# A change to a kernel

A Trainium2 kernel in raw Bass. Each change is traced through the code before it is run; then its result is given, and at the end why.

## The inputs

From the reference program:

~~~python
kernel_name = 'mk_adj_resnorm_d4_adj_r2_85d72c'
~~~

The reference program's inputs, by name, type and shape:

~~~text
x: float32 [8, 1024, 128]
adj: float32 [1024, 1024]
L0_gnn_g_w: float32 [257]
L0_gnn_g_b: float32 []
L0_gnn_weight: float32 [128, 128]
L0_gnn_bias: float32 [128]
L1_gnn_w: float32 [128, 128]
L1_gnn_a_src: float32 [128]
L1_gnn_a_dst: float32 [128]
L2_gnn_Theta1: float32 [640, 128]
L2_gnn_bias: float32 [128]
L3_gnn_weight_1: float32 [128, 128, 7]
~~~

## The kernel

This version passes the check below. Parts that the changes do not touch are left out, as marked.

~~~python
from contextlib import ExitStack
import concourse.bass as bass
from concourse import mybir
ALU = mybir.AluOpType
ACT = mybir.ActivationFunctionType
F32 = mybir.dt.float32
F32R = mybir.dt.float32r
BF16 = mybir.dt.bfloat16
U8 = mybir.dt.uint8
P = 128
S = 2
Q4 = 4
EPS = 1e-5
SLOPE = 0.2
FAR = -1e30
def gnn_kernel(
    nc: bass.Bass,
    x: bass.AP,
    adj: bass.AP,
    g_w: bass.AP,
    g_b: bass.AP,
    w_rel: bass.AP,
# ... lines 23 to 30 left out
):
    B, N, D = x.shape
    NB = N // P
    PAIRS = B // S
    QUADS = B // Q4
    HALF = N // 2
    K_CHEB = theta.shape[0] // D
    K_CONV = w_conv.shape[2]
# ... lines 39 to 43 left out
    at_kept = nc.dram_tensor("transposed_kept", (2, NB, P, NB, P), F32, kind="Internal").ap()
    sq_kept = nc.dram_tensor("square_kept", (2, NB, P, NB, P), F32, kind="Internal").ap()
    h_kept = nc.dram_tensor("h_kept", (B, P, NB, D), F32, kind="Internal").ap()
    dst_row = nc.dram_tensor("dst_row", (B, N), F32, kind="Internal").ap()
    shift_row = nc.dram_tensor("shift_row", (B, 2, N), F32, kind="Internal").ap()
    ctx = ExitStack()
    with ctx:
        def sb(name, shape, dt=F32):
            return ctx.enter_context(nc.sbuf_tensor(name, shape, dt))
        def sem(name):
            return ctx.enter_context(nc.semaphore(name))
        def twice(name, cols):
            with ExitStack() as c:
                plain = c.enter_context(nc.sbuf_tensor(f"{name}_plain", [P, cols], F32))
            return plain, sb(name, [P, cols], F32R)
# ... lines 59 to 63 left out
        r2, r2r = twice("r2", 4 * N)
        r3, r3r = twice("r3", 4 * N)
        r4, r4r = twice("r4", 4 * N)
        r5, r5r = twice("r5", 2 * N)
        h_ext = sb("h_ext", [P, S, NB, D + 1])
# ... lines 69 to 83 left out
        s_j = sb("s_j", [P, NB, S, 1])
        x_sum = sb("x_sum", [P, S, 2])
        u_sb = sb("u_sb", [P, S])
        mix = sb("mix", [P, S, D])
        row = sb("row", [P, S, D])
# ... lines 89 to 113 left out
        RING = 5
        ring = ctx.enter_context(nc.psum_tensor("ring", [P, RING, 512], F32))
        att = ctx.enter_context(nc.psum_tensor("att", [P, 3, 512], F32))
        GROUPS = [(0, 3), (3, 3), (6, 2)]
        TILES = 4
        def pair_of(p):
            return xq[p // 2][:, :, 2 * (p % 2):2 * (p % 2) + 2, :]
        def staged(n):
            return (r3, r4)[n // 4][:, (n % 4) * N:(n % 4 + 1) * N]
        theta_all = r3[:, 0:K_CHEB * D].rearrange("p (k o) -> p k o", o=D)
        conv_all = r3[:, N:N + K_CONV * D]
        v_hi = r0r[:, 0:2 * N].rearrange("p (n s d) -> p n s d", n=NB, s=S)
        v_lo = r0r[:, 2 * N:4 * N].rearrange("p (n s d) -> p n s d", n=NB, s=S)
        mask_n = r1[:].bitcast(BF16).rearrange("p (n c) -> p n c", n=NB)
        mask_t = r2[:, 0:2 * N].bitcast(U8).rearrange("p (n c) -> p n c", n=NB)
        def dst_bc(s):
            return r2[:, (2 + s) * N:(3 + s) * N]
        def x_t0(p):
            return (r5[:] if p % 2 == 0 else r4[:, 0:2 * N]).rearrange("p (s n) -> p s n", s=S)
        x_th = r4[:, 2 * N:3 * N]
        h_stage = r4[:, 3 * N:4 * N].rearrange("p (n d) -> p n d", n=NB)
        def shift_bc(s, k):
            return r4[:, (2 * s + k) * N:(2 * s + k + 1) * N]
        def pt(g):
            return r3[:, (g % TILES) * N:(g % TILES + 1) * N]
        def block_in(jb):
            return (r5, r0)[jb % 2][:, 0:N]
        def block_lo(jb):
            return (r5r, r0r)[jb % 2][:, 0:N]
        def block_hi(jb):
            return (r5r, r0r)[jb % 2][:, N:2 * N]
        def square_out(u, k):
            return r0r[:, 2 * N + (u % 2) * N + k * HALF:2 * N + (u % 2) * N + (k + 1) * HALF]
        x_t = r5[:].rearrange("p (n s d) -> p n s d", n=NB, s=S)
        def z(k, lo):
            return (r0r, r1r)[k][:, 2 * N * lo:2 * N * lo + 2 * N].rearrange("p (n c) -> p n c", n=NB)
        def x_split(lo):
            return r2r[:, 2 * N * lo:2 * N * lo + 2 * N].rearrange("p (n s d) -> p n s d", n=NB, s=S)
        u_t = h_ext[:].rearrange("p s n c -> p (s n c)")[:, 0:2 * N].rearrange("p (s n) -> p s n", s=S)
        def zq(q, lo):
            return ((r3r, r4r), (r0r, r1r))[q][lo][:].rearrange("p (n s d) -> p n s d", n=NB, s=Q4)
        place, kinds = {}, []
        def unit(kind, *name):
            place[name] = len(kinds)
            kinds.append(kind)
        def unit_x(p, s):
            for half in range(2):
                unit("a", "x", p, s, half)
        def unit_v(p):
            for s in range(S):
                for g in range(3):
                    unit("d", "v", p, s, g)
        def unit_at(ib):
            for half in range(2):
                unit("d", "at", ib, half)
        def unit_turn(p, s):
            for half in range(2):
                unit("a", "turn", p, s, half)
        def unit_head(p, s):
            for g in range(3):
                unit("a", "head", p, s, g)
        for s in range(S):
            unit_x(0, s)
        unit_v(0)
        unit("a", "wt")
        unit("a", "u", 0)
        unit("a", "wsd")
        unit_at(0)
        unit_at(1)
        unit("d", "sum", 0)
        unit_at(2)
        unit("d", "row", 0, 0)
        unit("d", "row", 0, 1)
        for ib in range(2, NB):
            if ib + 1 < NB:
                unit_at(ib + 1)
            unit("d", "row", 0, ib)
            if ib >= NB - 3 and ib < NB - 1:
                unit_x(1, ib - (NB - 3))
# ... lines 193 to 241 left out
        order = [kinds[:u + 1].count(kinds[u]) for u in range(len(kinds))]
        SQ_TILES = {1: (0, 1), 2: (2, 3), 3: (4, 5), 4: (6, 7), 6: (8, 9), 7: (10, 11), 8: (12, 13), 9: (14, 15)}
        HOP_TILES = {0: (3, 4), 1: (5, 6), 2: (7,), 4: (8, 9), 5: (10, 11), 6: (12, 13), 7: (14, 15)}
# ... lines 245 to 255 left out
        hi_done = sem("hi_done")
        wt_done = sem("wt_done")
        wsd_done = sem("wsd_done")
        w2_ready = sem("w2_ready")
        w3_ready = sem("w3_ready")
        at_saved = sem("at_saved")
        unit_ready = sem("unit_ready")
        freed = {"a": sem("freed_by_scalar"), "d": sem("freed_by_vector")}
        v_hi_done = sem("v_hi_done")
        mv0_ready = sem("mv0_ready")
        nm0_ready = sem("nm0_ready")
        norm0_done = sem("norm0_done")
        h_saved = [sem(f"h_saved{b}") for b in range(B)]
        h_in = [sem(f"h_in{s}") for s in range(S)]
        dst_out = [sem(f"dst_out{b}") for b in range(B)]
        dst_in = [sem(f"dst_in{s}") for s in range(S)]
        shift_ready = sem("shift_ready")
        shift_out = [sem(f"shift_out{b}") for b in range(B)]
        shift_in = [sem(f"shift_in{s}") for s in range(S)]
# ... lines 275 to 305 left out
        def v_view(bank, n):
            return ring[:, bank, 0:n * (D + 2)].rearrange("p (k c) -> p k c", c=D + 2)
        @block.sync
        def _(sp):
            def load_x(p):
                for s in range(S):
                    sp.dma_start(pair_of(p)[:, :, s, :], x_v[S * p + s]).then_inc(x_in[p], 16)
            def dst_to_row(b):
                sp.wait_ge(freed["a"], order[place["head", b // S, b % S, 2]])
                sp.dma_start(dst_row[b].rearrange("(ib p) -> p ib", p=P), e_sd[:, b, :, 1],
                             allow_slow_non_contiguous=True).then_inc(dst_out[b], 16)
                if b >= S:
                    sp.dma_start(h_kept[b], h_stage).then_inc(h_saved[b], 16)
            def spread_dst(b):
                sp.wait_ge(dst_out[b], 16)
                if b >= S:
                    sp.wait_ge(shift_ready, b - S + 1)
                else:
                    sp.wait_ge(mask_made, NB)
                sp.dma_start(dst_bc(b % S), dst_row[b].partition_broadcast(P)).then_inc(dst_in[b % S], 16)
            def shift_to_row(b):
                sp.wait_ge(shift_ready, b + 1)
                for k in range(2):
                    sp.dma_start(shift_row[b, k].rearrange("(ib p) -> p ib", p=P), shift[:, b, k, :],
                                 allow_slow_non_contiguous=True).then_inc(shift_out[b], 16)
            def spread_shift(b):
                sp.wait_ge(shift_out[b], 32)
                for k in range(2):
                    sp.dma_start(shift_bc(b % S, k), shift_row[b, k].partition_broadcast(P)).then_inc(shift_in[b % S], 16)
            def load_block(jb):
                sp.dma_start(block_in(jb).rearrange("p (n c) -> p n c", n=NB), adj_c[jb]).then_inc(block_ready[jb % 2], 16)
            def next_batch(b):
                sp.wait_ge(leaky_done, NB * (b - S + 1))
                spread_shift(b)
                sp.wait_ge(tile_free, NB * (b - S + 1))
                sp.wait_ge(h_saved[b], 16)
                sp.dma_start(h_ext[:, b % S, :, 0:D], h_kept[b]).then_inc(h_in[b % S], 16)
# ... lines 343 to 402 left out
            def store(q, b0, b1):
                sp.wait_ge(normed, q * NB + b1)
                for s in range(Q4):
                    sp.dma_start(out_v[Q4 * q + s][:, b0:b1, :], xq[q][:, b0:b1, s, :]).then_inc(stored, 16)
# ... lines 407 to 411 left out
        def _(pe):
            begun = [0]
            def bank(*name):
                u = place[name]
                if u >= RING:
                    pe.wait_ge(freed[kinds[u - RING]], order[u - RING])
                return u % RING
            def ready(ins, *name):
                assert begun[0] == place[name], (name, begun[0])
                begun[0] += 1
                ins.then_inc(unit_ready, 1)
            def transposes_x(p, s):
                if s == 0:
                    pe.wait_ge(x_in[p], 32)
                for half in range(2):
                    b = bank("x", p, s, half)
                    for k in range(4):
                        last = nc.tensor.transpose(ring[:, b, k * P:(k + 1) * P],
                                                   pair_of(p)[:, half * 4 + k, s, :], ident[:])
                    ready(last, "x", p, s, half)
            def transposes_adj(ib):
                pe.wait_ge(adj_in[ib], 16)
                for half in range(2):
                    b = bank("at", ib, half)
                    for k in range(4):
                        jb = half * 4 + k
                        last = nc.tensor.transpose(ring[:, b, k * P:(k + 1) * P],
                                                   staged(ib)[:, jb * P:(jb + 1) * P], ident[:])
                    ready(last, "at", ib, half)
            def values(p):
                for s in range(S):
                    pe.wait_ge(freed["a"], order[place["x", p, s, 1]])
                    for g, (b0, n) in enumerate(GROUPS):
                        b = bank("v", p, s, g)
                        for k in range(n):
                            last = nc.tensor.matmul(v_view(b, n)[:, k, :], x_t0(p)[:, s, (b0 + k) * P:(b0 + k + 1) * P],
                                                    w0[:], start=True, stop=True)
                        ready(last, "v", p, s, g)
            def weighted_inputs(p):
                b = bank("u", p)
                pe.wait_ge(freed["d"], order[place["v", p, S - 1, 2]])
                for s in range(S):
                    for jb in range(NB):
                        last = nc.tensor.matmul(ring[:, b, s * P:(s + 1) * P], pair_of(p)[:, jb, s, :],
                                                s_j[:, jb, s, :].to_broadcast([P, P]),
                                                start=(jb == 0), stop=(jb == NB - 1))
                ready(last, "u", p)
            def sums(p):
                b = bank("sum", p)
                pe.wait_ge(freed["a"], order[place["u", p]])
                for s in range(S):
                    for half in range(2):
                        nc.tensor.matmul(ring[:, b, s * D:(s + 1) * D],
                                         x_sum[:, s, half:half + 1].to_broadcast([P, P]), w0[:, 0:D],
                                         start=(half == 0), stop=(half == 1))
                for s in range(S):
                    last = nc.tensor.matmul(ring[:, b, (S + s) * D:(S + s + 1) * D],
                                            u_sb[:, s:s + 1].to_broadcast([P, P]), w0[:, 0:D], start=True, stop=True)
                ready(last, "sum", p)
            def relation_hop(p, ib):
                if p == 0:
                    pe.wait_ge(freed["d"], order[place["at", ib, 1]])
                b = bank("row", p, ib)
                for jb in range(NB):
                    for n, (a, v) in enumerate(((at_hi, v_hi), (at_hi, v_lo), (at_lo, v_hi))):
                        nc.tensor.matmul(ring[:, b, 0:S * D], a[:, jb, ib * P:(ib + 1) * P],
                                         v[:, jb, :, :].rearrange("p s d -> p (s d)"),
                                         start=(jb == 0 and n == 0), stop=False)
            def relation_mix(p, ib):
                b = place["row", p, ib] % RING
                if ib == 0:
                    pe.wait_ge(freed["d"], order[place["sum", p]])
                for s in range(S):
                    last = nc.tensor.matmul(ring[:, b, s * D:(s + 1) * D], x_t0(p)[:, s, ib * P:(ib + 1) * P],
                                            mix[:, s, :], start=False, stop=(s == S - 1))
                ready(last, "row", p, ib)
            def turn(p, s):
                for half in range(2):
                    pe.wait_ge(norm0_done, 2 * p + half + 1)
                    b = bank("turn", p, s, half)
                    for k in range(4):
                        last = nc.tensor.transpose(ring[:, b, k * P:(k + 1) * P],
                                                   pair_of(p)[:, half * 4 + k, s, :], ident[:])
                    ready(last, "turn", p, s, half)
            def heads(p, s):
                pe.wait_ge(freed["a"], order[place["turn", p, s, 1]])
                for g, (b0, n) in enumerate(GROUPS):
                    b = bank("head", p, s, g)
                    for k in range(n):
                        last = nc.tensor.matmul(v_view(b, n)[:, k, :], x_th[:, (b0 + k) * P:(b0 + k + 1) * P],
                                                w1[:], start=True, stop=True)
                    ready(last, "head", p, s, g)
# ... lines 504 to 516 left out
            def square(u):
                jb, half = u // 2, u % 2
                if half == 0:
                    pe.wait_ge(block_lo_done, jb + 1)
                b = bank("sq", u)
                hi = block_hi(jb).rearrange("p (n c) -> p n c", n=NB)
                lo = block_lo(jb).rearrange("p (n c) -> p n c", n=NB)
                for kb in range(NB):
                    for n, (w, m) in enumerate(((hi, at_hi), (hi, at_lo), (lo, at_hi))):
                        last = nc.tensor.matmul(ring[:, b, :], w[:, kb, :], m[:, kb, half * HALF:(half + 1) * HALF],
                                                start=(kb == 0 and n == 0), stop=(kb == NB - 1 and n == 2))
                ready(last, "sq", u)
            def times_w(b, ib, w, start):
                for s in range(S):
                    last = nc.tensor.matmul(ring[:, b, s * D:(s + 1) * D], x_t[:, ib, s, :], w,
                                            start=start, stop=(start or s == S - 1))
                return last
            def cheb_transposes(p):
                pe.wait_ge(norm1_done, S * p + S)
                for t in range(NB // 2):
                    b = bank("t", p, t)
                    for k in range(2):
                        for s in range(S):
                            last = nc.tensor.transpose(ring[:, b, (k * S + s) * P:(k * S + s + 1) * P],
                                                       pair_of(p)[:, 2 * t + k, s, :], ident[:])
                    ready(last, "t", p, t)
            def cheb_first(p, ib):
                if p == 0 and ib == 0:
                    pe.wait_ge(w2_ready, 1)
                pe.wait_ge(freed["a"], order[place["t", p, ib // 2]])
                b = bank("y", p, ib)
                ready(times_w(b, ib, w2[:, 0, :], True), "y", p, ib)
            def cheb_row(p, hop, ib):
                if p == 0 and hop == 0:
                    pe.wait_ge(a_lo_done, ib + 1)
                b = bank("h", p, hop, ib)
                for jb in range(NB):
                    if ib == 0:
                        before = place["y", p, jb] if hop == 0 else place["h", p, 0, jb]
                        pe.wait_ge(freed["d"], order[before])
                    for n, (a, lo) in enumerate(((at_hi, 0), (at_hi, 1), (at_lo, 0))):
                        nc.tensor.matmul(ring[:, b, 0:S * D], a[:, jb, ib * P:(ib + 1) * P], z(hop, lo)[:, jb, :],
                                         start=(jb == 0 and n == 0), stop=False)
                ready(times_w(b, ib, w2[:, hop + 1, :], False), "h", p, hop, ib)
            def conv_transposes(p):
                pe.wait_ge(norm2_done, 2 * p + 2)
                for t in range(NB // 2):
                    b = bank("t3", p, t)
                    for k in range(2):
                        for s in range(S):
                            last = nc.tensor.transpose(ring[:, b, (k * S + s) * P:(k * S + s + 1) * P],
                                                       pair_of(p)[:, 2 * t + k, s, :], ident[:])
                    ready(last, "t3", p, t)
# ... lines 570 to 582 left out
            def conv_products(p, ib):
                if ib == 0:
                    pe.wait_ge(freed["a"], order[place["ut", p, 1, S - 1]])
                b = bank("z", p, ib)
                for s in range(S):
                    half = ring[:, b, s * 2 * D:(s + 1) * 2 * D]
                    nc.tensor.matmul(half, x_t[:, ib, s, :], w3[:, 0:2, :].rearrange("p k d -> p (k d)"),
                                     start=True, stop=False)
                    last = nc.tensor.matmul(half, u_t[:, s, ib * P:(ib + 1) * P],
                                            w3[:, 2:4, :].rearrange("p k d -> p (k d)"), start=False, stop=True)
                ready(last, "z", p, ib)
            def conv_last(q, ib):
                if q == 0:
                    pe.wait_ge(at_in[ib], 64)
                b = bank("f", q, ib)
                for jb in range(NB):
                    if ib == 0:
                        pe.wait_ge(freed["d"], order[place["z", 2 * q + 1, jb]])
                    for n, (a, lo) in enumerate(((at_hi, 0), (at_hi, 1), (at_lo, 0))):
                        last = nc.tensor.matmul(ring[:, b, :], a[:, jb, ib * P:(ib + 1) * P],
                                                zq(q, lo)[:, jb, :, :].rearrange("p s d -> p (s d)"),
                                                start=(jb == 0 and n == 0), stop=(jb == NB - 1 and n == 2))
                ready(last, "f", q, ib)
            pe.wait_ge(made, 1)
            for s in range(S):
                transposes_x(0, s)
            pe.wait_ge(w_in, 16 * 7)
            values(0)
            pe.wait_ge(att_in, 48)
            ready(nc.tensor.transpose(ring[:, bank("wt"), 0:P], w1[:, 0:D], ident[:]), "wt")
            weighted_inputs(0)
            pe.wait_ge(wt_done, 1)
            ready(nc.tensor.matmul(ring[:, bank("wsd"), 0:2], att_w_t[:], a_sd[:], start=True, stop=True), "wsd")
            transposes_adj(0)
            transposes_adj(1)
            relation_hop(0, 0)
            sums(0)
            transposes_adj(2)
            relation_hop(0, 1)
            relation_mix(0, 0)
            relation_mix(0, 1)
            for ib in range(2, NB):
                if ib + 1 < NB:
                    transposes_adj(ib + 1)
                relation_hop(0, ib)
                relation_mix(0, ib)
                if ib >= NB - 3 and ib < NB - 1:
                    transposes_x(1, ib - (NB - 3))
            for p in range(1, PAIRS):
                values(p)
                weighted_inputs(p)
                relation_hop(p, 0)
                sums(p)
                relation_hop(p, 1)
                relation_mix(p, 0)
                relation_mix(p, 1)
                for ib in range(2, NB):
                    relation_hop(p, ib)
                    relation_mix(p, ib)
                    if ib == 3:
                        turn(p - 1, 0)
# ... lines 644 to 696 left out
        def _(act):
            def copy_x(p, s):
                if p == 1 and s == 0:
                    act.wait_ge(mask_made, NB // 2 + 2)
                for half in range(2):
                    u = place["x", p, s, half]
                    act.wait_ge(unit_ready, u + 1)
                    nc.scalar.activation(x_t0(p)[:, s, half * HALF:(half + 1) * HALF], ring[:, u % RING, :], ACT.Copy,
                                         accum_out=x_sum[:, s, half:half + 1]).then_inc(freed["a"], 1)
            def value_high(p):
                for s in range(S):
                    for g, (b0, n) in enumerate(GROUPS):
                        u = place["v", p, s, g]
                        act.wait_ge(unit_ready, u + 1)
                        nc.scalar.activation(v_hi[:, b0:b0 + n, s, :], v_view(u % RING, n)[:, :, 0:D], ACT.Copy,
                                             scale=w_r[:, 0:1]).then_inc(v_hi_done, 1)
            def copy_small(to, n, *name):
                u = place[name]
                act.wait_ge(unit_ready, u + 1)
                nc.scalar.activation(to, ring[:, u % RING, 0:n], ACT.Copy).then_inc(freed["a"], 1)
            def copy_weighted(p):
                u = place["u", p]
                act.wait_ge(unit_ready, u + 1)
                nc.scalar.activation(u_sb[:], ring[:, u % RING, 0:S * P].rearrange("p (s c) -> p s c", s=S)[:, :, 0],
                                     ACT.Copy).then_inc(freed["a"], 1)
            def at_high(ib):
                for half in range(2):
                    u = place["at", ib, half]
                    act.wait_ge(unit_ready, u + 1)
                    nc.scalar.activation(at_hi[:, 4 * half:4 * half + 4, ib * P:(ib + 1) * P],
                                         ring[:, u % RING, :].rearrange("p (k c) -> p k c", k=4),
                                         ACT.Copy).then_inc(hi_done, 1)
            def save_at(ib):
                act.wait_ge(freed["d"], order[place["at", ib, 1]])
                act.dma_start(at_kept[0, ib], at_hi[:, :, ib * P:(ib + 1) * P].bitcast(F32)).then_inc(at_saved, 16)
                act.dma_start(at_kept[1, ib], at_lo[:, :, ib * P:(ib + 1) * P].bitcast(F32)).then_inc(at_saved, 16)
            def norm0(p, half):
                act.wait_ge(nm0_ready, 2 * p + half + 1)
                for ib in range(4 * half, 4 * half + 4):
                    for s in range(S):
                        blk = pair_of(p)[:, ib, s, :]
                        last = nc.scalar.activation(blk, blk, ACT.Identity, bias=nm0[:, ib, s:s + 1],
                                                    scale=rs0[:, ib, s:s + 1])
                last.then_inc(norm0_done, 1)
            def copy_turn(p, s):
                if p == 0 and s == 0:
                    act.wait_ge(mask_made, NB)
                for half in range(2):
                    u = place["turn", p, s, half]
                    act.wait_ge(unit_ready, u + 1)
                    nc.scalar.activation(x_th[:, half * HALF:(half + 1) * HALF], ring[:, u % RING, :],
                                         ACT.Copy).then_inc(freed["a"], 1)
            def copy_heads(p, s):
                b = S * p + s
                if b > S:
                    act.wait_ge(h_saved[b - 1], 16)
                for g, (b0, n) in enumerate(GROUPS):
                    u = place["head", p, s, g]
                    act.wait_ge(unit_ready, u + 1)
                    src = v_view(u % RING, n)
                    to = h_ext[:, s, b0:b0 + n, 0:D] if p == 0 else h_stage[:, b0:b0 + n, :]
                    nc.scalar.activation(to, src[:, :, 0:D], ACT.Copy)
                    nc.scalar.activation(e_sd[:, b, b0:b0 + n, :], src[:, :, D:D + 2], ACT.Copy).then_inc(freed["a"], 1)
            def expo(g):
                b, jb = g // NB, g % NB
                act.wait_ge(masked, g + 1)
                nc.scalar.activation(pt(g), pt(g), ACT.Exp, bias=e_d2[:, b, jb:jb + 1]).then_inc(exp_done, 1)
            def norm1(b):
                p, s = b // S, b % S
                act.wait_ge(nm1_ready, b + 1)
                for ib in range(NB):
                    blk = pair_of(p)[:, ib, s, :]
                    last = nc.scalar.activation(blk, blk, ACT.Identity, bias=nm1[:, s, ib:ib + 1],
                                                scale=rs1[:, s, ib:ib + 1])
                last.then_inc(norm1_done, 1)
            def block_high(jb):
                act.wait_ge(block_ready[jb % 2], 16 * (jb // 2 + 1))
                nc.scalar.activation(block_hi(jb), block_in(jb), ACT.Copy).then_inc(block_hi_done, 1)
            def square_high(u):
                if u >= 2:
                    act.wait_ge(sq_saved[u % 2], 32 * (u // 2))
                act.wait_ge(unit_ready, place["sq", u] + 1)
                nc.scalar.activation(square_out(u, 0), ring[:, place["sq", u] % RING, :],
                                     ACT.Copy).then_inc(sq_hi_done, 1)
            def save_square(u):
                jb, half = u // 2, u % 2
                act.wait_ge(freed["d"], order[place["sq", u]])
                for k in range(2):
                    act.dma_start(sq_kept[k, 4 * half:4 * half + 4, :, jb, :].rearrange("i p c -> p i c"),
                                  square_out(u, k).bitcast(F32).rearrange("p (i c) -> p i c", i=4)).then_inc(sq_saved[u % 2], 16)
            def plain_high(n):
                act.wait_ge(plain_in[n], 16)
                if n == 0:
                    act.wait_ge(mask_t_made, NB)
                nc.scalar.activation(at_hi[:, :, n * P:(n + 1) * P], at_lo_plain[:, :, n * P:(n + 1) * P],
                                     ACT.Copy).then_inc(a_hi_done, 1)
            def copy_t(kind, p, t):
                u = place[kind, p, t]
                act.wait_ge(unit_ready, u + 1)
                nc.scalar.activation(x_t[:, 2 * t:2 * t + 2, :, :].rearrange("p k s d -> p (k s d)"),
                                     ring[:, u % RING, :], ACT.Copy).then_inc(freed["a"], 1)
            def high(p, k, ib):
                if p == 0 and k == 0 and ib == 0:
                    for parity in range(2):
                        act.wait_ge(sq_saved[parity], 32 * NB)
                if p == 0 and k == 1 and ib == 0:
                    act.wait_ge(shift_ready, B)
                u = place["y", p, ib] if k == 0 else place["h", p, 0, ib]
                act.wait_ge(unit_ready, u + 1)
                nc.scalar.activation(z(k, 0)[:, ib, :], ring[:, u % RING, 0:S * D], ACT.Copy).then_inc(z_hi_done, 1)
            def norm2(p, half):
                act.wait_ge(nm2_ready, 2 * p + half + 1)
                for ib in range(4 * half, 4 * half + 4):
                    for s in range(S):
                        blk = pair_of(p)[:, ib, s, :]
                        last = nc.scalar.activation(blk, blk, ACT.Identity, bias=nm2[:, ib, s:s + 1],
                                                    scale=rs2[:, ib, s:s + 1])
                last.then_inc(norm2_done, 1)
            def x_high(p):
                if p == 0:
                    act.wait_ge(masked, NB * B)
                else:
                    act.wait_ge(unit_ready, place["ut", p - 1, 1, S - 1] + 1)
                nc.scalar.activation(x_split(0), pair_of(p), ACT.Copy).then_inc(x_hi_done, 1)
            def copy_u(p, half, s):
                u = place["ut", p, half, s]
                act.wait_ge(unit_ready, u + 1)
                nc.scalar.activation(u_t[:, s, half * HALF:(half + 1) * HALF], ring[:, u % RING, :],
                                     ACT.Copy).then_inc(freed["a"], 1)
            def conv_high(p, ib):
                u = place["z", p, ib]
                act.wait_ge(unit_ready, u + 1)
                nc.scalar.activation(zq(p // 2, 0)[:, ib, 2 * (p % 2):2 * (p % 2) + 2, :],
                                     ring[:, u % RING, :].rearrange("p (s c) -> p s c", s=S)[:, :, 0:D],
                                     ACT.Copy).then_inc(zq_hi_done, 1)
            col = g_w.rearrange("(n a) -> n a", a=1)
            act.dma_start(w0[:, 0:D], w_rel).then_inc(w_in, 16)
# ... lines 834 to 842 left out
            for s in range(S):
                copy_x(0, s)
            act.wait_ge(w_in, 16 * 7)
            value_high(0)
            u = place["wt",]
            act.wait_ge(unit_ready, u + 1)
            nc.scalar.activation(att_w_t[:], ring[:, u % RING, 0:P], ACT.Copy).then_inc(freed["a"], 1)
            act.wait_ge(freed["a"], order[u])
            act.sem_inc(wt_done, 1)
            copy_weighted(0)
            copy_small(w1[:, D:D + 2], 2, "wsd")
            act.wait_ge(freed["a"], order[place["wsd",]])
            act.sem_inc(wsd_done, 1)
            for ib in range(NB):
                at_high(ib)
                if ib >= NB - 2:
                    copy_x(1, ib - (NB - 2))
            norm0(0, 0)
            for p in range(1, PAIRS):
                value_high(p)
                copy_weighted(p)
                norm0(p - 1, 1)
                if p < PAIRS - 1:
                    for ib in range(4 * (p - 1), 4 * (p - 1) + 2):
                        save_at(ib)
                copy_turn(p - 1, 0)
                copy_heads(p - 1, 0)
                if p < PAIRS - 1:
                    for ib in range(4 * (p - 1) + 2, 4 * (p - 1) + 4):
                        save_at(ib)
                copy_turn(p - 1, 1)
                if p + 1 < PAIRS:
# ... lines 875 to 948 left out
        def _(dve):
            count = [0]
            def link(ins):
                count[0] += 1
                ins.then_inc(step, 1)
                dve.wait_ge(step, count[0])
            def value_low(p):
                for s in range(S):
                    for g, (b0, n) in enumerate(GROUPS):
                        u = place["v", p, s, g]
                        src = v_view(u % RING, n)
                        dve.wait_ge(v_hi_done, p * 2 * 3 + s * 3 + g + 1)
                        nc.vector.scalar_tensor_tensor(
                            out=v_lo[:, b0:b0 + n, s, :], in0=src[:, :, 0:D], scalar=w_r[:, 0:1],
                            in1=v_hi[:, b0:b0 + n, s, :].bitcast(F32), op0=ALU.mult, op1=ALU.subtract)
                        nc.vector.tensor_copy(s_j[:, b0:b0 + n, s, :], src[:, :, D + 1:D + 2]).then_inc(freed["d"], 1)
            def mask_plain(n):
                dve.wait_ge(adj_in[n], 16)
                nc.vector.tensor_scalar(mask_n[:, n, :], staged(n), 0.0, FAR, ALU.is_le, ALU.mult).then_inc(mask_made, 1)
            def at_low(ib):
                for half in range(2):
                    dve.wait_ge(hi_done, 2 * ib + half + 1)
                    sl = (slice(None), slice(4 * half, 4 * half + 4), slice(ib * P, (ib + 1) * P))
                    nc.vector.tensor_tensor(at_lo[sl], ring[:, place["at", ib, half] % RING, :].rearrange("p (k c) -> p k c", k=4),
                                            at_hi[sl].bitcast(F32), ALU.subtract).then_inc(freed["d"], 1)
            def mask_turned(jb):
                nc.vector.tensor_scalar(mask_t[:, jb, :], at_hi[:, jb, :].bitcast(F32), 0.0, None,
                                        ALU.is_le).then_inc(mask_t_made, 1)
            def sums(p):
                u = place["sum", p]
                dve.wait_ge(unit_ready, u + 1)
                src = ring[:, u % RING, :].rearrange("p (k s d) -> p k s d", k=2, s=S)
                for t in range(S):
                    nc.vector.scalar_tensor_tensor(out=mix[:, t, :], in0=src[:, 0, t, :], scalar=g_i[:, 0:1],
                                                   in1=ident[:], op0=ALU.mult, op1=ALU.add)
                link(nc.vector.tensor_tensor(row[:], src[:, 1, :, :],
                                             bias0[:].unsqueeze(1).broadcast_to([P, S, D]), ALU.add))
                nc.vector.scalar_tensor_tensor(out=row[:], in0=src[:, 0, :, :], scalar=gb[:, 0:1],
                                               in1=row[:], op0=ALU.mult, op1=ALU.add).then_inc(freed["d"], 1)
                dve.wait_ge(freed["d"], order[u])
            def relation(p, ib):
                u = place["row", p, ib]
                dve.wait_ge(unit_ready, u + 1)
                nc.vector.tensor_tensor(pair_of(p)[:, ib, :, :], ring[:, u % RING, 0:S * D].rearrange("p (s d) -> p s d", s=S),
                                        row[:], ALU.add).then_inc(freed["d"], 1)
                dve.wait_ge(freed["d"], order[u])
                for s in range(S):
                    last = nc.vector.bn_stats(stats[:, ib % 2, s, :], pair_of(p)[:, ib, s, :])
                link(last)
                if p > 0 and ib % 4 == 0:
                    dve.wait_ge(nm0_ready, 2 * (p - 1) + ib // 4 + 1)
                for s in range(S):
                    last = nc.vector.bn_aggr(mv0[:, ib, s, :], stats[:, ib % 2, s, :])
                last.then_inc(mv0_ready, 1)
            def maximum(b, b0, b1):
# ... lines 1004 to 1007 left out
                for ib in range(b0, b1):
                    count[0] += 1
                    nc.vector.tensor_tensor_reduce(unwanted[:], mask_n[:, ib, :], dst_bc(b % S), 1.0, 3 * FAR,
                                                   ALU.add, ALU.max, top[:, ib:ib + 1]).then_inc(step, 1)
                    dve.wait_ge(step, count[0])
                if b1 < NB:
# ... lines 1014 to 1021 left out
            def scores(g):
                b, jb = g // NB, g % NB
                if jb == 0:
                    dve.wait_ge(shift_in[b % S], 32 * (b // S + 1))
                if g >= TILES:
                    dve.wait_ge(tile_free, g - TILES + 1)
                nc.vector.scalar_tensor_tensor(out=pt(g), in0=shift_bc(b % S, 0), scalar=e_d8[:, b, jb:jb + 1],
                                               in1=shift_bc(b % S, 1), op0=ALU.add, op1=ALU.max).then_inc(leaky_done, 1)
                dve.wait_ge(leaky_done, g + 1)
                nc.vector.scalar_tensor_tensor(out=pt(g), in0=mask_t[:, jb, :], scalar=FAR, in1=pt(g),
                                               op0=ALU.mult, op1=ALU.add).then_inc(masked, 1)
# ... lines 1033 to 1046 left out
            def attended_stats(b):
                p, s = b // S, b % S
                dve.wait_ge(att_free, b + 1)
                for ib in range(NB):
                    last = nc.vector.bn_stats(stats1[:, ib, :], pair_of(p)[:, ib, s, :])
                link(last)
                if b >= S:
                    dve.wait_ge(nm1_ready, b - S + 1)
                for ib in range(NB):
                    last = nc.vector.bn_aggr(mv1[:, s, ib, :], stats1[:, ib, :])
                last.then_inc(mv1_ready, 1)
            def block_low(jb):
                dve.wait_ge(block_hi_done, jb + 1)
                nc.vector.tensor_tensor(block_lo(jb), block_in(jb), block_hi(jb).bitcast(F32),
                                        ALU.subtract).then_inc(block_lo_done, 1)
            def square_low(u):
                dve.wait_ge(sq_hi_done, u + 1)
                nc.vector.tensor_tensor(square_out(u, 1), ring[:, place["sq", u] % RING, :],
                                        square_out(u, 0).bitcast(F32), ALU.subtract).then_inc(freed["d"], 1)
            def plain_low(n):
                dve.wait_ge(a_hi_done, n + 1)
                sl = (slice(None), slice(None), slice(n * P, (n + 1) * P))
                nc.vector.tensor_tensor(at_lo[sl], at_lo_plain[sl], at_hi[sl].bitcast(F32),
                                        ALU.subtract).then_inc(a_lo_done, 1)
            def low(p, k, ib):
                if p == 0 and k == 0 and ib == 0:
                    for parity in range(2):
                        dve.wait_ge(sq_saved[parity], 32 * NB)
                u = place["y", p, ib] if k == 0 else place["h", p, 0, ib]
                dve.wait_ge(z_hi_done, p * 2 * NB + k * NB + ib + 1)
                nc.vector.tensor_tensor(z(k, 1)[:, ib, :], ring[:, u % RING, 0:S * D], z(k, 0)[:, ib, :].bitcast(F32),
                                        ALU.subtract).then_inc(freed["d"], 1)
# ... lines 1079 to 1095 left out
            def x_low(p):
                dve.wait_ge(x_hi_done, p + 1)
                nc.vector.tensor_tensor(x_split(1), pair_of(p), x_split(0).bitcast(F32), ALU.subtract).then_inc(x_lo_done, 1)
            def conv_low(p, ib):
                u = place["z", p, ib]
                sl = (slice(None), ib, slice(2 * (p % 2), 2 * (p % 2) + 2), slice(None))
                src = ring[:, u % RING, :].rearrange("p (s c) -> p s c", s=S)
                dve.wait_ge(zq_hi_done, p * NB + ib + 1)
                nc.vector.tensor_tensor(zq(p // 2, 1)[sl], src[:, :, 0:D], zq(p // 2, 0)[sl].bitcast(F32), ALU.subtract)
                nc.vector.tensor_tensor(pair_of(p)[:, ib, :, :], src[:, :, D:2 * D], pair_of(p)[:, ib, :, :],
                                        ALU.add).then_inc(freed["d"], 1)
            def convolved(q, ib):
                u = place["f", q, ib]
                blk = xq[q][:, ib, :, :]
                dve.wait_ge(unit_ready, u + 1)
                nc.vector.tensor_tensor(blk, ring[:, u % RING, :].rearrange("p (s d) -> p s d", s=Q4), blk,
                                        ALU.add).then_inc(freed["d"], 1)
                dve.wait_ge(freed["d"], order[u])
                for s in range(Q4):
                    last = nc.vector.bn_stats(stats[:, ib % 2, s, :], xq[q][:, ib, s, :])
# ... lines 1116 to 1119 left out
            def norm3(q, ib):
                dve.wait_ge(rs3_ready, q * NB + ib + 1)
                for s in range(Q4):
                    blk = xq[q][:, ib, s, :]
                    last = nc.vector.tensor_scalar(blk, blk, mv3[:, ib % 2, s, 0:1], rs3[:, ib % 2, s:s + 1],
                                                   ALU.subtract, ALU.mult)
                last.then_inc(normed, 1)
            def cheb_weights():
                dve.wait_ge(theta_in, 16)
                th = theta_all
                nc.vector.tensor_tensor(w2[:, 1, :], th[:, 1, :], th[:, 3, :], ALU.add)
                link(nc.vector.tensor_tensor(w2[:, 0, :], th[:, 2, :], th[:, 4, :], ALU.add))
                link(nc.vector.tensor_tensor(w2[:, 2, :], th[:, 0, :], w2[:, 0, :], ALU.subtract))
                nc.vector.tensor_scalar(w2[:, 0, :], w2[:, 0, :], 2.0, None, ALU.mult).then_inc(w2_ready, 1)
            def conv_weights():
                dve.wait_ge(conv_in, 16)
                cv = conv_all.rearrange("p (o k) -> p k o", k=K_CONV)
                nc.vector.tensor_copy(w3[:, 1, :], cv[:, 0, :])
                for k, to in ((1, 3), (2, 0), (3, 2)):
                    last = nc.vector.tensor_tensor(w3[:, to, :], cv[:, k, :], cv[:, k + 3, :], ALU.add)
                last.then_inc(w3_ready, 1)
            dve.wait_ge(w_in, 16 * 7)
            value_low(0)
            mask_plain(0)
            at_low(0)
            mask_plain(1)
            at_low(1)
            dve.wait_ge(made, 1)
            sums(0)
            mask_plain(2)
            at_low(2)
            relation(0, 0)
            relation(0, 1)
            for ib in range(2, NB):
                if ib + 1 < NB:
                    mask_plain(ib + 1)
                    at_low(ib + 1)
                relation(0, ib)
            for p in range(1, PAIRS):
                value_low(p)
                if p == 1:
                    for jb in range(4):
                        mask_turned(jb)
                else:
                    maximum(S * (p - 2), 0, 3)
                sums(p)
                relation(p, 0)
                relation(p, 1)
                if p == 1:
                    mask_turned(4)
# ... lines 1170 to 1261 left out
        def _(pool):
            count = [0]
            tt = pool.tensor_tensor
            def link(ins):
                count[0] += 1
                ins.then_inc(pool_step, 1)
                pool.wait_ge(pool_step, count[0])
            def roots(mv, rs, nm, grid, done):
                tt(neg_m[:].rearrange("p (a b) -> p a b", b=grid), mv[:, :, :, 0],
                   minus_t[:].rearrange("p (a b) -> p a b", b=grid), ALU.mult)
                link(tt(var_e[:].rearrange("p (a b) -> p a b", b=grid), mv[:, :, :, 1],
                        eps_t[:].rearrange("p (a b) -> p a b", b=grid), ALU.add))
                link(tt(rs, var_e[:].rearrange("p (a b) -> p a b", b=grid),
                        half_t[:].rearrange("p (a b) -> p a b", b=grid), ALU.pow))
                link(tt(nm, neg_m[:].rearrange("p (a b) -> p a b", b=grid), rs, ALU.mult))
                pool.sem_inc(done, 1)
            def roots0(p, half):
                sl = slice(4 * half, 4 * half + 4)
                pool.wait_ge(mv0_ready, NB * p + 4 * half + 4)
                if p > 0:
                    pool.wait_ge(norm0_done, 2 * (p - 1) + half + 1)
                roots(mv0[:, sl, :, :], rs0[:, sl, :], nm0[:, sl, :], S, nm0_ready)
            def roots1(b):
                s = b % S
                pool.wait_ge(mv1_ready, b + 1)
                if b >= S:
                    pool.wait_ge(norm1_done, b - S + 1)
                roots(mv1[:, s:s + 1, :, :], rs1[:, s:s + 1, :], nm1[:, s:s + 1, :], NB, nm1_ready)
            def roots2(p, half):
                sl = slice(4 * half, 4 * half + 4)
                pool.wait_ge(mv2_ready, NB * p + 4 * half + 4)
                if p > 0:
                    pool.wait_ge(norm2_done, 2 * (p - 1) + half + 1)
                roots(mv2[:, sl, :, :], rs2[:, sl, :], nm2[:, sl, :], S, nm2_ready)
            pool.memset(ident[:], 0.0).then_inc(zeroed, 1)
            pool.wait_ge(zeroed, 1)
            pool.affine_select(out=ident[:], in_=ident[:], compare_op=ALU.not_equal, fill=1.0,
                               base=0, pattern=[[-1, P]], channel_multiplier=1).then_inc(made, 1)
            pool.memset(eps_t[:], EPS)
            pool.memset(half_t[:], -0.5)
            pool.memset(h_ext[:, :, :, D:D + 1], 1.0)
            link(pool.memset(minus_t[:], -1.0))
            for p in range(PAIRS):
                for half in range(2):
                    roots0(p, half)
            roots1(0)
            roots1(1)
            for p in range(PAIRS):
                if p + 1 < PAIRS:
                    roots1(S * p + S)
# ... lines 1312 to 1314 left out
            for n in range(QUADS * NB):
                k = n % 2
                pool.wait_ge(mv3_ready, n + 1)
                if n > 0:
                    pool.wait_ge(rs3_ready, n)
                link(tt(var_e[:, 0:Q4], mv3[:, k, :, 1], eps_t[:, 0:Q4], ALU.add))
                tt(rs3[:, k, :], var_e[:, 0:Q4], half_t[:, 0:Q4], ALU.pow).then_inc(rs3_ready, 1)
_INS = ['x', 'adj', 'L0_gnn_g_w', 'L0_gnn_g_b', 'L0_gnn_weight', 'L0_gnn_bias', 'L1_gnn_w', 'L1_gnn_a_src',
        'L1_gnn_a_dst', 'L2_gnn_Theta1', 'L2_gnn_bias', 'L3_gnn_weight_1']
_OUTS = [((8, 1024, 128), 'float32')]
def kernel(**inputs):
# ... lines 1326 to 1331 left out
    for name in _INS:
        a = _np.ascontiguousarray(inputs[name]).reshape(_np.shape(inputs[name]) or (1,))
        arrays[f"in_{name}_dram"] = a
        args.append(nc.dram_tensor(f"in_{name}_dram", a.shape, _mybir.dt.from_np(a.dtype), kind="ExternalInput").ap())
    for i, (shape, dtype) in enumerate(_OUTS):
        dt = _mybir.dt.from_np(_np.dtype(dtype))
        args.append(nc.dram_tensor(f"out_{i}_dram", shape, dt, kind="ExternalOutput").ap())
# ... lines 1339 to 1343 left out
~~~

## The check

Each version is built for the chip and then run in the instruction-level simulator with its race detector on. The run must end, and the outputs must be finite and agree with the reference within bounds. A version can fail by a data race, a semaphore race, a deadlock, NaN or inf, wrong values, a read of memory that it has not written, or a refusal by the build. The simulator fills memory that was never written with NaN and refuses most reads of bytes that still belong to an earlier tile. The race detector takes semaphore waits and drains, with what follows from them, as order. Queue order serves between TensorE's matmuls and transposes, except in the row-tile case below; on another engine it does not order a compute instruction's write after an earlier compute instruction's read, whatever the distance. It also counts as data races, when nothing orders them, two engines on one PSUM bank and 32-partition quadrant, reads included; two matmuls from different row tiles of one tiling mode into one bank and quadrant; and two Pool instructions in which different Q7 cores both read or both write the same 16 partitions, the cores being counted from each operand's start partition. A wait on an engine's compute instruction covers its earlier compute instructions. Most reads of SBUF or PSUM bytes last written under another tensor's name are refused, padding included.

## Change 1, to the kernel above

~~~diff
--- before.py
+++ after.py
@@ -130,6 +130,8 @@
             return r2[:, (2 + s) * N:(3 + s) * N]
         def x_t0(p):
             return (r5[:] if p % 2 == 0 else r4[:, 0:2 * N]).rearrange("p (s n) -> p s n", s=S)
+        def weighted(p):
+            return (r2[:, 2 * N:4 * N], r5[:], r4[:, 0:2 * N], r3[:, 0:2 * N])[p].rearrange("p (s n d) -> p s n d", s=S, n=NB)
         x_th = r4[:, 2 * N:3 * N]
         h_stage = r4[:, 3 * N:4 * N].rearrange("p (n d) -> p n d", n=NB)
         def shift_bc(s, k):
@@ -176,10 +178,10 @@
             unit_x(0, s)
         unit_v(0)
         unit("a", "wt")
-        unit("a", "u", 0)
         unit("a", "wsd")
         unit_at(0)
         unit_at(1)
+        unit("a", "u", 0)
         unit("d", "sum", 0)
         unit_at(2)
         unit("d", "row", 0, 0)
@@ -262,6 +264,7 @@
         unit_ready = sem("unit_ready")
         freed = {"a": sem("freed_by_scalar"), "d": sem("freed_by_vector")}
         v_hi_done = sem("v_hi_done")
+        z_ready = sem("z_ready")
         mv0_ready = sem("mv0_ready")
         nm0_ready = sem("nm0_ready")
         norm0_done = sem("norm0_done")
@@ -449,12 +452,9 @@
                         ready(last, "v", p, s, g)
             def weighted_inputs(p):
                 b = bank("u", p)
-                pe.wait_ge(freed["d"], order[place["v", p, S - 1, 2]])
-                for s in range(S):
-                    for jb in range(NB):
-                        last = nc.tensor.matmul(ring[:, b, s * P:(s + 1) * P], pair_of(p)[:, jb, s, :],
-                                                s_j[:, jb, s, :].to_broadcast([P, P]),
-                                                start=(jb == 0), stop=(jb == NB - 1))
+                pe.wait_ge(z_ready, p + 1)
+                for s in range(S):
+                    last = nc.tensor.matmul(ring[:, b, s:s + 1], row[:, s, :], h_ext[:, 0, 0, D:D + 1], start=True, stop=True)
                 ready(last, "u", p)
             def sums(p):
                 b = bank("sum", p)
@@ -473,6 +473,8 @@
                     pe.wait_ge(freed["d"], order[place["at", ib, 1]])
                 b = bank("row", p, ib)
                 for jb in range(NB):
+                    if ib == 0 and jb % 3 == 0:
+                        pe.wait_ge(freed["d"], order[place["v", p, S - 1, jb // 3]])
                     for n, (a, v) in enumerate(((at_hi, v_hi), (at_hi, v_lo), (at_lo, v_hi))):
                         nc.tensor.matmul(ring[:, b, 0:S * D], a[:, jb, ib * P:(ib + 1) * P],
                                          v[:, jb, :, :].rearrange("p s d -> p (s d)"),
@@ -610,11 +612,11 @@
             values(0)
             pe.wait_ge(att_in, 48)
             ready(nc.tensor.transpose(ring[:, bank("wt"), 0:P], w1[:, 0:D], ident[:]), "wt")
-            weighted_inputs(0)
             pe.wait_ge(wt_done, 1)
             ready(nc.tensor.matmul(ring[:, bank("wsd"), 0:2], att_w_t[:], a_sd[:], start=True, stop=True), "wsd")
             transposes_adj(0)
             transposes_adj(1)
+            weighted_inputs(0)
             relation_hop(0, 0)
             sums(0)
             transposes_adj(2)
@@ -630,8 +632,8 @@
                     transposes_x(1, ib - (NB - 3))
             for p in range(1, PAIRS):
                 values(p)
+                relation_hop(p, 0)
                 weighted_inputs(p)
-                relation_hop(p, 0)
                 sums(p)
                 relation_hop(p, 1)
                 relation_mix(p, 0)
@@ -714,11 +716,6 @@
                 u = place[name]
                 act.wait_ge(unit_ready, u + 1)
                 nc.scalar.activation(to, ring[:, u % RING, 0:n], ACT.Copy).then_inc(freed["a"], 1)
-            def copy_weighted(p):
-                u = place["u", p]
-                act.wait_ge(unit_ready, u + 1)
-                nc.scalar.activation(u_sb[:], ring[:, u % RING, 0:S * P].rearrange("p (s c) -> p s c", s=S)[:, :, 0],
-                                     ACT.Copy).then_inc(freed["a"], 1)
             def at_high(ib):
                 for half in range(2):
                     u = place["at", ib, half]
@@ -849,19 +846,20 @@
             nc.scalar.activation(att_w_t[:], ring[:, u % RING, 0:P], ACT.Copy).then_inc(freed["a"], 1)
             act.wait_ge(freed["a"], order[u])
             act.sem_inc(wt_done, 1)
-            copy_weighted(0)
             copy_small(w1[:, D:D + 2], 2, "wsd")
             act.wait_ge(freed["a"], order[place["wsd",]])
             act.sem_inc(wsd_done, 1)
             for ib in range(NB):
                 at_high(ib)
+                if ib == 1:
+                    copy_small(u_sb[:], S, "u", 0)
                 if ib >= NB - 2:
                     copy_x(1, ib - (NB - 2))
             norm0(0, 0)
             for p in range(1, PAIRS):
                 value_high(p)
-                copy_weighted(p)
                 norm0(p - 1, 1)
+                copy_small(u_sb[:], S, "u", p)
                 if p < PAIRS - 1:
                     for ib in range(4 * (p - 1), 4 * (p - 1) + 2):
                         save_at(ib)
@@ -962,6 +960,13 @@
                             out=v_lo[:, b0:b0 + n, s, :], in0=src[:, :, 0:D], scalar=w_r[:, 0:1],
                             in1=v_hi[:, b0:b0 + n, s, :].bitcast(F32), op0=ALU.mult, op1=ALU.subtract)
                         nc.vector.tensor_copy(s_j[:, b0:b0 + n, s, :], src[:, :, D + 1:D + 2]).then_inc(freed["d"], 1)
+            def weigh(p):
+                for s in range(S):
+                    last = nc.vector.tensor_tensor(weighted(p)[:, s, :, :], pair_of(p)[:, :, s, :],
+                                                   s_j[:, :, s, :].to_broadcast([P, NB, D]), ALU.mult)
+                link(last)
+                nc.vector.tensor_reduce(row[:], weighted(p).rearrange("p s n d -> p s d n"), mybir.AxisListType.X,
+                                        ALU.add).then_inc(z_ready, 1)
             def mask_plain(n):
                 dve.wait_ge(adj_in[n], 16)
                 nc.vector.tensor_scalar(mask_n[:, n, :], staged(n), 0.0, FAR, ALU.is_le, ALU.mult).then_inc(mask_made, 1)
@@ -1140,6 +1145,8 @@
                 last.then_inc(w3_ready, 1)
             dve.wait_ge(w_in, 16 * 7)
             value_low(0)
+            dve.wait_ge(freed["d"], order[place["v", 0, S - 1, 2]])
+            weigh(0)
             mask_plain(0)
             at_low(0)
             mask_plain(1)
@@ -1157,6 +1164,8 @@
                 relation(0, ib)
             for p in range(1, PAIRS):
                 value_low(p)
+                dve.wait_ge(freed["d"], order[place["v", p, S - 1, 2]])
+                weigh(p)
                 if p == 1:
                     for jb in range(4):
                         mask_turned(jb)
@@ -1293,13 +1302,13 @@
                 if p > 0:
                     pool.wait_ge(norm2_done, 2 * (p - 1) + half + 1)
                 roots(mv2[:, sl, :, :], rs2[:, sl, :], nm2[:, sl, :], S, nm2_ready)
+            pool.memset(h_ext[:, :, :, D:D + 1], 1.0)
             pool.memset(ident[:], 0.0).then_inc(zeroed, 1)
             pool.wait_ge(zeroed, 1)
             pool.affine_select(out=ident[:], in_=ident[:], compare_op=ALU.not_equal, fill=1.0,
                                base=0, pattern=[[-1, P]], channel_multiplier=1).then_inc(made, 1)
             pool.memset(eps_t[:], EPS)
             pool.memset(half_t[:], -0.5)
-            pool.memset(h_ext[:, :, :, D:D + 1], 1.0)
             link(pool.memset(minus_t[:], -1.0))
             for p in range(PAIRS):
                 for half in range(2):
~~~

### Trace

1. The diff, in order.
- `weighted(p)`: new view, 2N floats, of r2[2N:4N], r5, r4[0:2N], r3[0:2N].
- Unit list: "u",0 moves behind wsd and at(0), at(1).
- New semaphore `z_ready`.
- `weighted_inputs`: waits `z_ready`; two matmuls of `row` against one h_ext ones column, out [P,1] each.
- `relation_hop`: waits on v units when ib == 0.
- PE order: u(0) after transposes_adj(1); for p>=1 hop(p,0) comes before u(p).
- ACT: `copy_weighted` replaced by `copy_small(u_sb[:], S, "u", p)`, moved.
- DVE: new `weigh`, called after `value_low`.
- Pool: the h_ext ones memset goes first.

2. Shapes and arithmetic. N=1024, NB=8, D=128, S=2, so "(s n d)" is 2048 = 2N in all four views. `s_j[:, :, s, :]` is [P,8,1], broadcast to [P,8,128]. The reduce input is p s d n with n innermost, output [P,2,128] = `row`. The matmul gives out[d] = sum over p of row[p,s,d]·1, which equals the old sum over jb and p of x·s_j. Output columns 0 and 1 match `ring[:, b, 0:2]` copied to u_sb [P,2]. The second start=True clears bits, not data, in that bank (the Trainium skill's PSUM page), so column 0 keeps its value. The operands are fp32 SBUF and the output is fp32 PSUM. Legal.

3. Do the ones exist at the first u matmul? Pool's `memset(h_ext[:, :, :, D:D + 1], 1.0)` now precedes the affine_select that increments `made`; PE starts with `pe.wait_ge(made, 1)`. A wait covers earlier Pool instructions. In the old place, the memset stood after that increment. `copy_heads` and `next_batch` write only 0:D, and u_t overlays h_ext only in the conv phase. The column holds for p=0..3.

4. Ring numbering at p=0: x 0-3, v 4-9, wt 10, wsd 11, at(0) 12-13, at(1) 14-15, u 16, sum 17, at(2) 18-19, row 20-21. PE ready calls: wt, wsd, at0, at1, u, sum, at2, row0, row1. The assert agrees. Waits: at(1,1)=15 needs 10; u=16 needs 11; row(0,0)=20 needs 15; sum=17 needs 12; row(0,1)=21 needs 16. ACT frees x, wt, wsd, then u after at_high(1), then x(1): the "a" order agrees. The "d" order is v, at0, at1, sum, at2, row0, unchanged.

5. Can this loop in p=0? PE at u(0) waits z_ready 1; DVE reaches weigh(0) straight after value_low(0), needing only v_hi_done. ACT's at_high(0) and (1) need at units, issued before u. at(1) needs only wt freed. Then sums waits for u's copy, which ACT makes without needing at(2). No cycle.

6. p>=1: part of the unit list is left out. The printed ready order stays v, u, sum, row, because `relation_hop` calls no ready. With v at base..base+5, u, sum, row(p,0) at base+6, +7, +8 (as the printed ready calls require), row's bank waits on base+3 = v(p,1,0), freed by DVE after both readers. u's bank waits on base+1, sum's on base+2. The hop's open bank (base+3)%5 differs from u's (base+1)%5 and sum's (base+2)%5.

7. The removed wait on v(p,1,2) guarded v_hi/v_lo for the hop. New waits: jb 0 needs g 0, jb 3 needs g 1, jb 6 needs g 2, for s=1. GROUPS cover 0-2, 3-5, 6-7, and s=0 is freed before. v_hi precedes through `v_hi_done`. Every jb is covered; the later ib follow on DVE's complete count.

8. ACT at p>=1: norm0(p-1,1) now precedes the u copy. It needs nm0_ready from Pool, which needs mv0 of relation(p-1,7), already in DVE's past, and an earlier norm0. Nothing there depends on u(p). No cycle.

9. DVE hazards in `weigh`. s_j RAW: `dve.wait_ge(freed["d"], order[...v,p,1,2])` closes it. Products to reduce: `link(last)` covers both multiplies. Is `row` still being read? relation(p-1,7) reads it and then waits on its own freed count; PE's older read lies before that unit_ready. The reduce's write against sums(p)' write: sums waits unit_ready of sum, after PE's z_ready wait and its reads. pair_of(p) has arrived through x_in, the transposes and v. Later writers (relation, norm0) follow the linked multiplies. s_j's next rewrite at p+1 is after the same link.

10. Scratch bytes. weighted(0), r2[2N:4N]: the later dst_bc DMA waits `mask_made` NB, incremented after weigh(0) on DVE, so the wait covers the reduce. weighted(1), r5 = x_t0(0): last read by relation_mix(0,7), whose unit DVE awaited in relation(0,7). The next writer copy_x(2) cannot be started on ACT before x_t0(2) is due; its call is in left-out lines after `copy_small(u_sb[:], S, "u", 1)`, which waits for u(1) and so z_ready 2. Closed as far as printed.

11. weighted(2), r4[0:2N] = x_t0(1): last read by relation_mix(1,7), likewise awaited. x_th and h_stage occupy 2N:4N. copy_x(3) is behind u(2)'s copy by the same placing. shift_bc overlays these bytes, yet x_t0(3) needs them throughout p=3, so shift spreading has to come later.

12. weighted(3), r3[0:2N]: staged(0..1) were consumed in p=0 by mask_plain and transposes. pt tiles come after scores. Are theta_all (columns 0-639) and conv_all (1024-1791) still unread? The calls of cheb_weights and conv_weights and their loads are left out. They must precede pt(0), and nothing printed puts them after weigh(3). This remains open but without a shown failure. All four scratch views are written and read under the plain name, so no foreign-name read arises.

13. PE's removed reads of s_j and pair_of carried no other wait. u_sb is rewritten at p after unit_ready u(p), which is behind PE's sums(p-1) reads in order.

14. Weighing: no printed line fails. The riskiest access is the r3 scratch at p=3, with its theta/conv neighbours unseen; among the printed ones it is the early hop, closed by `pe.wait_ge(freed["d"], order[place["v", p, S - 1, jb // 3]])`. The forecast is a pass.

Verdict before the run: it passes the check (chance of passing: 82 in 100).

### Result

The version passed the check. It also gave the right result on a Trainium2 chip.

## Why change 1 passed

A near version failed with a data race:

~~~text
RaceCondition: Single-core race (core 0)
READ(h_ext) without proper synchronization with prior op WRITE(h_ext) which is Pool instruction #10, but this READ is only synchronized with Pool instructions through #7.
Prior Instruction I-8890 :  PL Memset out=[dt.float32@h_ext_set+128:[[2064, 128], [129, 16]]] mode=Const constant=1065353216 
Current Instruction I-359 :  PE Matmult wait:S[z_ready]>=1 out=[dt.float32@ring_set+512:[[2560, 128], [1, 1]]] in=[dt.float32@h_ext_set+128:[[2064, 128], [1, 1]], dt.float32@row_set:[[256, 128], [1, 128]]] start_tensor_calc=True stop_tensor_calc=True tile_size=(128, 128) tile_position=(0, 0) 
~~~

From that version to this one:

~~~diff
--- before.py
+++ after.py
@@ -474,4 +474,6 @@
                 b = bank("row", p, ib)
                 for jb in range(NB):
+                    if ib == 0 and jb % 3 == 0:
+                        pe.wait_ge(freed["d"], order[place["v", p, S - 1, jb // 3]])
                     for n, (a, v) in enumerate(((at_hi, v_hi), (at_hi, v_lo), (at_lo, v_hi))):
                         nc.tensor.matmul(ring[:, b, 0:S * D], a[:, jb, ib * P:(ib + 1) * P],
@@ -1301,4 +1303,5 @@
                     pool.wait_ge(norm2_done, 2 * (p - 1) + half + 1)
                 roots(mv2[:, sl, :, :], rs2[:, sl, :], nm2[:, sl, :], S, nm2_ready)
+            pool.memset(h_ext[:, :, :, D:D + 1], 1.0)
             pool.memset(ident[:], 0.0).then_inc(zeroed, 1)
             pool.wait_ge(zeroed, 1)
@@ -1307,5 +1310,4 @@
             pool.memset(eps_t[:], EPS)
             pool.memset(half_t[:], -0.5)
-            pool.memset(h_ext[:, :, :, D:D + 1], 1.0)
             link(pool.memset(minus_t[:], -1.0))
             for p in range(PAIRS):
~~~

The easiest place to break is the first `weighted_inputs(0)`, which now multiplies by `h_ext[:, 0, 0, D:D + 1]`, a column of ones that Pool writes. PE's printed waits before it are `pe.wait_ge(made, 1)` and waits on DVE, ACT and DMA, none of which names the memset. The rule, stated with the check, is that a wait on an engine's compute instruction covers its earlier compute instructions. Here `pool.memset(h_ext[:, :, :, D:D + 1], 1.0)` stands before the `affine_select` that increments `made`, so PE's first wait covers it.

The near version had that memset after `half_t`. Its message names Pool instruction #10, the h_ext memset, as synchronised only through #7. The printed order `affine_select`, `eps_t`, `half_t`, `h_ext` makes #7 likely the `affine_select`. `z_ready` comes from DVE and orders nothing later on Pool.

For p >= 1 the hop runs before `weighted_inputs(p)` and loses its wait on the last v unit. The added `pe.wait_ge(freed["d"], order[place["v", p, S - 1, jb // 3]])` at jb 0, 3 and 6 matches GROUPS (0,3), (3,3), (6,2). A version lacking only that line was not run. The run confirms the version on the simulator and on the chip.

The trace in hindsight. The forecast was right. Step 3 decided it: the memset precedes the increment of `made`, and the old place came after it. Step 7 closed the hop.

Step 5 is false in "at(1) needs only wt freed": unit 14 needs unit 9, v(0,1,2), freed by DVE, and unit 15 needs wt, unit 10. Step 12 is false in "conv_all (1024-1791)": `cv[:, k + 3, :]` reaches index 6, so K_CONV is at least 7 and the columns run to at least 1919.

Steps 10, 11 and 12 rested partly on left-out lines for copy_x, the shift spreading and the theta and conv loads. The pass settles those doubts for this version. Step 14 ranked the r3 scratch and the hop as riskiest and left out the ones column.

To carry over. When a change makes an engine read a constant earlier than before, find the wait that this reader already passes and check that the constant's write stands before the instruction that meets it. When a consumer moves ahead of a block, give it back the waits which that block carried.
